# Attention-output row loads for the O projection split by row tile, with the projection's waits and the per-segment semaphore count adjusted

A Trainium2 kernel in raw Bass, reviewed for correctness before it was run.

## The reference

~~~python
import numpy as np
import jax
import jax.numpy as jnp
def _softmax(x, axis=-1):
    return jax.nn.softmax(x, axis=axis)
def _gelu(x):
    return jax.nn.gelu(x, approximate=True)
def _silu(x):
    return jax.nn.silu(x)
def _sigmoid(x):
    return jax.nn.sigmoid(x)
def _layernorm(x, axis=-1, eps=1e-05):
    m = jnp.mean(x, axis=axis, keepdims=True)
    v = jnp.var(x, axis=axis, keepdims=True)
    return (x - m) / jnp.sqrt(v + eps)
def _scatter_add(tgt, idx, src, axis=0):
    return tgt.at[idx].add(src)
def _segment_sum(src, seg, n):
    return jax.ops.segment_sum(src, seg, n)
kernel_name = 'mk_xattn_ffn_d1_seqx_r2_876ec2'
def setup_inputs(seed: int=0):
    np.random.seed(seed)
    _w = jnp.asarray
    def _rec_inputs():
        import jax
        import jax.numpy as jnp
        _rk = jax.random.key(seed)
        x = -0.0002928 + 1 * jax.random.normal(jax.random.fold_in(_rk, 1), (4, 1024, 512), jnp.float32)
        _lenS = 1024 - jax.random.randint(jax.random.fold_in(_rk, 7), (4,), 0, max(1, 1024 // 4) + 1, jnp.int32)
        _lenS2 = 2048 - jax.random.randint(jax.random.fold_in(_rk, 8), (4,), 0, max(1, 2048 // 4) + 1, jnp.int32)
        _ctx_1024P = jax.random.normal(jax.random.fold_in(_rk, 11), (4, 16, 512), jnp.float32)
        _ctx_1024c = jax.random.dirichlet(jax.random.fold_in(_rk, 511), 0.3 * jnp.ones((16,), jnp.float32), (4, 2048))
        _ctx_1024t = jnp.einsum('bsk,bkd->bsd', _ctx_1024c, _ctx_1024P)
        _ctx_1024t = _ctx_1024t * jax.lax.rsqrt(jnp.mean(jnp.square(_ctx_1024t)) + 1e-12) * 0.953939
        ctx_1024 = -1.39393e-06 + 0.999914 * (_ctx_1024t + 0.3 * jax.random.normal(jax.random.fold_in(_rk, 611), (4, 2048, 512), jnp.float32))
        _validS = jnp.arange(1024)[None, :] < _lenS[:, None]
        _validS2 = jnp.arange(2048)[None, :] < _lenS2[:, None]
        _causal = jnp.tril(jnp.ones((1024, 1024), dtype=bool))
        mask_BxS_bf1 = jnp.ones((4, 1024), dtype=bool)
        return (x, ctx_1024, mask_BxS_bf1)
    x, ctx_1024, mask_BxS_bf1 = _rec_inputs()
    def _L0_xattn_setup():
        import jax, jax.numpy as jnp
        import numpy as np
        NUM_HEADS = 16
        TOKEN_DIM = 512
        D_HEAD = TOKEN_DIM // NUM_HEADS
        def masked_softmax(scores, mask):
            scores = jnp.clip(scores, -50.0, 50.0)
            exp_scores = jnp.exp(scores)
            if mask is not None:
                exp_scores = jnp.where(mask, exp_scores, 0.0)
            denom = jnp.sum(exp_scores, axis=-1, keepdims=True)
            denom = jnp.where(denom <= 0.0, 1.0, denom)
            return exp_scores / denom
        key = jax.random.key(seed)
        ks = jax.random.split(key, 8)
        B, Sq, Sk = (2, 1024, 1024)
        scale = 1.0 / np.sqrt(TOKEN_DIM)
        return {'Q': jax.random.normal(ks[0], (B, Sq, TOKEN_DIM), dtype=jnp.float32), 'K': jax.random.normal(ks[1], (B, Sk, TOKEN_DIM), dtype=jnp.float32), 'V': jax.random.normal(ks[2], (B, Sk, TOKEN_DIM), dtype=jnp.float32), 'mask': jnp.ones((B, Sq), dtype=bool), 'W_q': jax.random.normal(ks[3], (TOKEN_DIM, TOKEN_DIM), dtype=jnp.float32) * scale, 'W_k': jax.random.normal(ks[4], (TOKEN_DIM, TOKEN_DIM), dtype=jnp.float32) * scale, 'W_v': jax.random.normal(ks[5], (TOKEN_DIM, TOKEN_DIM), dtype=jnp.float32) * scale, 'W_o': jax.random.normal(ks[6], (TOKEN_DIM, TOKEN_DIM), dtype=jnp.float32) * scale}
    _L0_xattn_all = _L0_xattn_setup()
    _L0_xattn_in = {k: v for k, v in _L0_xattn_all.items() if k in ('W_q', 'W_k', 'W_v', 'W_o')}
    del _L0_xattn_all
    def _L0_ffn_setup():
        import jax, jax.numpy as jnp
        import numpy as np
        INT8_MAX = 127.0
        def _absmax_scale(x, axes):
            amax = jnp.max(jnp.abs(x), axis=axes, keepdims=True)
            return jnp.maximum(amax, 1e-12) / INT8_MAX
        key = jax.random.key(seed)
        k1, k2 = jax.random.split(key)
        lhs = jax.random.normal(k1, (4, 4096, 512), dtype=jnp.float32)
        rhs = jax.random.normal(k2, (512, 512), dtype=jnp.float32)
        return {'lhs': lhs, 'rhs': rhs}
    _L0_ffn_all = _L0_ffn_setup()
    _L0_ffn_in = {k: v for k, v in _L0_ffn_all.items() if k in ('rhs',)}
    del _L0_ffn_all
    return {'x': x, 'ctx_1024': ctx_1024, 'mask_BxS_bf1': mask_BxS_bf1, 'L0_xattn_W_q': _L0_xattn_in['W_q'], 'L0_xattn_W_k': _L0_xattn_in['W_k'], 'L0_xattn_W_v': _L0_xattn_in['W_v'], 'L0_xattn_W_o': _L0_xattn_in['W_o'], 'L0_ffn_rhs': _L0_ffn_in['rhs']}
def reference(x, ctx_1024, mask_BxS_bf1, L0_xattn_W_q, L0_xattn_W_k, L0_xattn_W_v, L0_xattn_W_o, L0_ffn_rhs):
    import jax
    import jax.numpy as jnp
    def _L0_xattn_ref(Q, K, V, mask, W_q, W_k, W_v, W_o):
        import jax, jax.numpy as jnp
        import numpy as np
        NUM_HEADS = 16
        TOKEN_DIM = 512
        D_HEAD = TOKEN_DIM // NUM_HEADS
        def masked_softmax(scores, mask):
            scores = jnp.clip(scores, -50.0, 50.0)
            exp_scores = jnp.exp(scores)
            if mask is not None:
                exp_scores = jnp.where(mask, exp_scores, 0.0)
            denom = jnp.sum(exp_scores, axis=-1, keepdims=True)
            denom = jnp.where(denom <= 0.0, 1.0, denom)
            return exp_scores / denom
        B = Q.shape[0]
        q = (Q @ W_q.T).reshape(B, -1, NUM_HEADS, D_HEAD).transpose(0, 2, 1, 3)
        k = (K @ W_k.T).reshape(B, -1, NUM_HEADS, D_HEAD).transpose(0, 2, 1, 3)
        v = (V @ W_v.T).reshape(B, -1, NUM_HEADS, D_HEAD).transpose(0, 2, 1, 3)
        scores = jnp.einsum('bhqd,bhkd->bhqk', q, k) / np.sqrt(D_HEAD)
        m = mask[:, None, :, None] if mask is not None else None
        attn = masked_softmax(scores, m)
        out = jnp.einsum('bhqk,bhkd->bhqd', attn, v)
        out = out.transpose(0, 2, 1, 3).reshape(B, -1, NUM_HEADS * D_HEAD)
        return out @ W_o.T
    def _L0_ffn_ref(lhs, rhs):
        import jax, jax.numpy as jnp
        import numpy as np
        INT8_MAX = 127.0
        def _absmax_scale(x, axes):
            amax = jnp.max(jnp.abs(x), axis=axes, keepdims=True)
            return jnp.maximum(amax, 1e-12) / INT8_MAX
        lhs_scale = _absmax_scale(lhs, (2,))
        rhs_scale = _absmax_scale(rhs, (0,))
        q_lhs = jnp.clip(jnp.round(lhs / lhs_scale), -INT8_MAX, INT8_MAX).astype(jnp.int8)
        q_rhs = jnp.clip(jnp.round(rhs / rhs_scale), -INT8_MAX, INT8_MAX).astype(jnp.int8)
        acc = jax.lax.dot_general(q_lhs, q_rhs, (((2,), (0,)), ((), ())), preferred_element_type=jnp.int32)
        return acc.astype(jnp.float32) * lhs_scale * rhs_scale
    x = x + _L0_xattn_ref(_layernorm(x, axis=-1), ctx_1024, ctx_1024, mask_BxS_bf1, L0_xattn_W_q, L0_xattn_W_k, L0_xattn_W_v, L0_xattn_W_o)
    x = x + _L0_ffn_ref(_layernorm(x, axis=-1), L0_ffn_rhs)
    return x
_drawn_inputs = setup_inputs
def setup_inputs(seed=0):
    import zlib
    import numpy as np
    out = dict(_drawn_inputs(seed))
    spreads = {}
    factors = {}
    for name, (base, spread) in spreads.items():
        noise = np.random.default_rng([zlib.crc32(name.encode()), seed]).standard_normal(out[name].shape)
        drawn = base * np.exp(spread * noise) if base else spread * noise
        out[name] = jnp.asarray(drawn.astype(out[name].dtype))
    for name, factor in factors.items():
        out[name] = (out[name] * factor).astype(out[name].dtype)
    return out
~~~

## The kernel before

This version passed the check below.

Parts that the change does not touch are left out, as marked.

~~~python
import math
from contextlib import ExitStack
import concourse.bass as bass
from concourse import mybir
F32, F32R, BF16, U8, I32 = mybir.dt.float32, mybir.dt.float32r, mybir.dt.bfloat16, mybir.dt.uint8, mybir.dt.int32
ALU, ACT, AX = mybir.AluOpType, mybir.ActivationFunctionType, mybir.AxisListType
B, SQ, SK, D, H = 4, 1024, 2048, 512, 16
DH = D // H
G = 4
P = 128
KC = D // P
QB = 512
KT = SK // P
STEPS = 2 * KT
LAG = 2
RING = 4
CTX_HALF = 256
ROWS = 256
EPS = 1e-5
ROUND = 1.5 * 2 ** 23
CLIP = 50.0
SAFE_NORMS = 0.96 * CLIP * CLIP * DH
CREDIT = 1
THIRDS = 3
BOTH = {
# ... lines 26 to 38 left out
FIRST_BATCH = {
# ... lines 40 to 43 left out
ENDING = {
# ... lines 45 to 49 left out
ENDING_LAST = {
# ... lines 51 to 87 left out
PIECES = "KVXQOTFNRU"
SOON = "KQXNOF"
STAGE_C = ("O", "T", "F", "orows", "load_xr", "quant", "whole", "out")
AHEAD = (("load_raw", 2), ("split", 2))
PER_BATCH = ("N", "bound", "flag")
DIRECT, DIRECT_LAST = (15,), (14, 15)
D_BANK = 6
ROW_TILES = 12
ROW_EVENTS = ("O", "norm", "quant", "whole", "T", "F", "add")
ROW_PAIRS = (
# ... lines 98 to 101 left out
ROWS_AT = {event: {row[e]: n for n, row in enumerate(ROW_PAIRS)} for e, event in enumerate(ROW_EVENTS)}
# ... lines 103 to 110 left out
D_BEFORE = order_of_the_bank()
ROW_LOADS = {0: 0, 1: 5, 2: 5, 3: 5, 4: 1, 5: 1, 6: 7, 7: 7, 8: 2, 9: 2, 10: 6, 11: 6}
# ... lines 113 to 133 left out
    def pieces(self, slot):
        return [p for p in self.at(slot) if p[0] in PIECES]
    def count(self, *kinds):
        return sum(p[0] in kinds and not (p[0] in "VO" and p[-1]) for slot in range(STEPS) for p in self.at(slot))
    def has(self, *event):
        return sum(p == event for slot in range(STEPS) for p in self.at(slot))
    def opens(self, p):
        return self.part == 0 and (p[0] == "Q" or p[1] == 0)
    def tiles(self):
        out = []
        for slot in range(STEPS):
            for p in self.pieces(slot):
                if p[0] not in "VO" or p[-1] == 0:
                    out.append(p[:-1] if p[0] in "VO" else p)
        return out
    def nth(self, *tile):
        ended = [p[:-1] if p[0] in "VO" else p for slot in range(STEPS) for p in self.pieces(slot) if p[0] not in "VO" or p[-1] == THIRDS - 1]
        return ended.index(tile) + 1
    def adds_to(self, qb, kt):
        return sum(self.adds[:qb]) + max(self.added[qb].index(kt), 1)
SEGMENTS = []
for rows in ([(1, 0, 0, 0, -1, c) for c in range(G)], [(1, 1, 0, int(c > 0), 0, c) for c in range(G)],
             [(1, 1, 1, 1, b, c) for b in range(1, B - 1) for c in range(G)],
             [(0, 1, 0, 1, B - 1, c) for c in range(G)], [(0, 0, 0, 1, B, G)]):
    for row in rows:
        SEGMENTS.append(Segment(len(SEGMENTS), *row))
FIRST_B, FIRST_C = (min(s for s, g in enumerate(SEGMENTS) if on(g)) for on in (lambda g: g.b, lambda g: g.c))
for before, segment in zip(SEGMENTS, SEGMENTS[1:]):
    segment.before = before
EVACUATED = {"K": "lo_done", "Q": "lo_done", "X": "lo_done", "V": "v_copied", "O": "x1_done", "T": "qT_copied", "F": "y_scaled",
             "N": "norms_read", "R": "scale_copied", "U": "rhs_copied"}
class Tile:
    def __init__(self, seg, key, bank, done, before):
        self.s, self.key, self.bank = seg.s, key, bank
        self.freed = EVACUATED[key[0]]
        self.done = done
        self.before = before
def lay_out_tiles():
    last, table, ring = {}, {}, 0
    for seg in SEGMENTS:
        done, turn = {}, 0
        for key in seg.tiles():
            if not seg.b:
                bank = ring % 7
                ring += 1
            elif seg.a and key[0] in "VO":
                bank = D_BANK
            else:
                bank = 4 + turn % 2
                turn += 1
            freed = EVACUATED[key[0]]
            done[freed] = done.get(freed, 0) + (2 if key[0] == "N" else 1)
            table[seg.s, key] = last[bank] = Tile(seg, key, bank, done[freed], last.get(bank))
    return table
TILES = lay_out_tiles()
LAST_ALONE = {this.bank: this for this in TILES.values() if not SEGMENTS[this.s].b}
LAST_BOTH = {this.bank: this for this in TILES.values() if SEGMENTS[this.s].b}
STAGED = 12
COUNTS = {
    **{f"x_loaded{n}": (lambda g, n=n: 16 * (g.has("load_x", n) + g.has("load_x", n + 2) + (g.s == 0))) for n in range(2)},
    "raw_loaded0": lambda g: 16 * g.has("load_raw", 2), "raw_loaded1": lambda g: 16 * (g.has("load_raw", 1) + (g.s == 0)),
    "orows_loaded": (0, 0, 32), "xr_loaded": (0, 0, 32),
    **{f"k_loaded{n}": (lambda g: 64 * g.b * (1 + g.final)) for n in range(4)},
    **{f"v_loaded{n}": (lambda g: 16 * g.b * (1 + g.final)) for n in range(4)},
    "q_loaded0": (0, 64, 0), "q_loaded1": (0, 64, 0),
    **{f"{part}_stored{n}": (lambda seg, n=n: 0 if not seg.a else 16 * STAGED // 4 if not seg.b else 16 * STAGED // 2 if n < 2 else 0)
       for part in ("hi", "lo") for n in range(4)},
    "v_stored": (64, 0, 0), "o_stored": (0, 64, 0), "y_stored": (0, 0, 32),
    "bound_gathered": lambda g: 16 * g.count("bound"),
    "denoms_spread": (0, 32, 0), "recips_stored": (0, 32, 0), "recips_loaded": (0, 32, 0),
    "scores_full": (0, 64, 0), "step_summed": (0, 32, 0), "acc_summed": lambda g: g.b * sum(len(steps) > 0 for steps in g.direct), "denoms_full": (0, 2, 0),
    "tile_full": lambda g: len(g.tiles()),
    "squared": lambda g: g.count("K", "Q"),
    "exp_done": (0, 64, 0), "ctx_hi_done": lambda g: g.count("split"), "hi_done": lambda g: g.count("K", "Q", "X"),
    "v_copied": lambda g: g.count("V"), "qT_copied": lambda g: g.count("T"), "scale_copied": lambda g: g.count("R"), "rhs_copied": lambda g: g.count("U"),
    "denoms_copied": (0, 2, 0), "sums_copied": (0, 2, 0),
    "norms_read": lambda g: 2 * g.count("N"), "bound_ready": lambda g: g.count("bound"), "flag_ready": lambda g: g.count("flag"),
    "add_done": lambda g: g.b * sum(g.adds), "ctx_split": lambda g: g.count("split"), "lo_done": lambda g: g.count("K", "Q", "X"),
    "recips_ready": (0, 2, 0),
    "dve_chain": lambda g: 2 * g.count("stats", "O") + 4 * g.count("quant"), "var_ready": lambda g: g.count("stats", "O"), "xn_ready": lambda g: g.count("apply"),
    "x1_done": lambda g: g.count("O"), "rounded": lambda g: g.count("quant"), "q8_ready": lambda g: g.count("whole"), "y_scaled": lambda g: g.count("F"),
    "probs_ready": (0, 64, 0), "maxed": lambda g: g.count("K", "Q"), "folded": lambda g: sum(not g.opens(p) for slot in range(STEPS) for p in g.pieces(slot) if p[0] in "KQ"),
    "rstd_ready": lambda g: g.count("stats", "O"), "y_added": lambda g: g.count("F"),
    "attn_normed": (0, 2, 0), "attn_hi": (0, 2, 0), "attn_split": (0, 2, 0),
}
class Counter:
    def __init__(self, sems, s):
        self.sems, self.s = sems, s
    def per(self, name, seg):
        if callable(COUNTS[name]):
            return COUNTS[name](seg)
        a, b, c = COUNTS[name]
        return a * seg.a + b * seg.b + c * seg.c
    def wait_alone(self, eng, name, k):
        self.wait(eng, name, k)
        eng.sem_inc(self.sems["waits_alone"], 1)
    def wait(self, eng, name, k):
        value = CREDIT + sum(self.per(name, g) for g in SEGMENTS[:self.s]) + k
        if value >= 1:
            eng.wait_ge(self.sems[name], value)
def program(nc, x, ctxT, mask, wqT, wkT, wvT, woT, rhsT, out):
    es = ExitStack()
    with es:
        def sb(name, shape, dt=F32):
            return es.enter_context(nc.sbuf_tensor(name, shape, dt))
        def pb(name, shape, dt=F32):
            return es.enter_context(nc.psum_tensor(name, shape, dt))
        def sem(name):
            return es.enter_context(nc.semaphore(name))
        k_parts = nc.dram_tensor("k_parts", (B * G, 2, P, SK), F32).ap()
        q_parts = nc.dram_tensor("q_parts", (B * G, 2, P, SQ), F32).ap()
        v_parts = nc.dram_tensor("v_parts", (B * G, P, KT, P), F32).ap()
        o_parts = nc.dram_tensor("o_parts", (B * G, 2, P, SQ), F32).ap()
        recip_row = nc.dram_tensor("recip_row", (G, QB), F32).ap()
        w_hi = {n: sb(f"w{n}_hi", [P, KC, D], F32R) for n in "qkvo"}
        w_lo = {n: sb(f"w{n}_lo", [P, KC, D], F32R) for n in "qkvo"}
        rhs_q = sb("rhs_q", [P, KC, D], BF16)
        rhs_scale = sb("rhs_scale", [P, D])
        ident = sb("ident", [P, P])
        ident_bf = sb("ident_bf", [P, P], BF16)
        ones = sb("ones", [P, DH])
        mask_u8 = sb("mask_u8", [P, B * SQ // P], U8)
        mask_f = sb("mask_f", [P, B * SQ // P])
# ... lines 257 to 265 left out
        ctx_lo = sb("ctx_lo", [P, KC, CTX_HALF], F32R)
        stage_hi = sb("stage_hi", [P, 2, ROWS], F32R)
        stage_lo = sb("stage_lo", [P, 2, ROWS], F32R)
        v_stage = sb("v_stage", [P, D])
        row_hi = sb("row_hi", [P, KC, ROWS], F32R)
        row_lo = sb("row_lo", [P, KC, ROWS], F32R)
        x_in = sb("x_in", [P, D])
        xr = sb("xr", [P, D])
# ... lines 274 to 293 left out
        norms = sb("norms", [H, 2])
        squares = sb("squares", [P, 2, ROWS], BF16)
        kmax = sb("kmax", [P, KC, P], BF16)
        qmax = sb("qmax", [P, KC, P], BF16)
# ... lines 298 to 332 left out
        CHUNKS = [slice(0, 2), slice(2, KC)]
        WIDTHS = [slice(0, P), slice(P, 2 * P), slice(2 * P, D)]
# ... lines 335 to 338 left out
        NCONST = 6
# ... lines 340 to 344 left out
        LAST = (B - 2) * SQ // P
        NROWS, FULL = 2 * SQ // P, ROW_TILES
# ... lines 347 to 358 left out
        def f_qT(n):
            return (raw[:, 2 + n % 2, :].bitcast(BF16) if n < FULL else end_bf[:, 1, n % 4, :]).rearrange("p (k t) -> p k t", k=KC)
        f_hi, f_lo = (w[:, :, :].rearrange("p k t -> p (k t)")[:, 0:QB] for w in (row_hi, row_lo))
        f_names = [f"{name}{n}" for name, count in (("x_loaded", 2), ("x_last", 4), ("y_stored", 2)) for n in range(count)] + [f"rows_loaded{n}" for n in range(8)] + \
            ["o_full", "x1_done", "chain", "var_ready", "rstd_ready", "shifted", "applied", "inv_ready", "rounded", "q8_ready", "t_full", "qT_copied", "f_full",
# ... lines 364 to 401 left out
        def copy_turned(act, n, src):
# ... lines 403 to 405 left out
            nc.scalar.copy(f_qT(n), src[:, 0:QB // 2].bitcast(BF16).rearrange("p (k t) -> p k t", k=KC)).then_inc(fs["qT_copied"], 1)
        def turn_rows(pe, n, dst):
            pe.wait_ge(fs["q8_ready"], n + 1)
            for kc in range(KC):
                last = nc.tensor.transpose(dst[:, 0:QB // 2].bitcast(BF16)[:, kc * P:(kc + 1) * P], f_q8(n)[:, kc * P:(kc + 1) * P], ident_bf[:, :])
            last.then_inc(fs["t_full"], 1)
        def feed_forward(pe, n, dst):
            pe.wait_ge(fs["qT_copied"], n + 1)
            for kc in range(KC):
                last = nc.tensor.matmul(dst, f_qT(n)[:, kc, :], rhs_q[:, kc, :], start=(kc == 0), stop=(kc == KC - 1))
            last.then_inc(fs["f_full"], 1)
        def power_rows(pool, n):
# ... lines 418 to 432 left out
        def load_o_rows(sp, block, heads, cols, done):
            j, at = (B - 2 + block // 2) * G, block % 2 * QB
            for part in range(2):
                sp.dma_start(f_rows[block][part][:, heads, cols].bitcast(F32),
                             o_parts[j + heads.start:j + heads.stop, part, :, at + cols.start:at + cols.stop].rearrange("g p t -> p g t")) \
                    .then_inc(fs[done], 16)
        def last_rows_sync(sp):
# ... lines 440 to 447 left out
            at_end.wait_alone(sp, "o_stored", -64)
        def keep_warm(dst, count):
            for _ in range(count):
                nc.tensor.matmul(dst[:, 0:P], ident[:, :], ident[:, :], start=True, stop=True)
        def last_rows_tensor(pe):
            at_end.wait(pe, "exp_done", 0)
# ... lines 454 to 499 left out
            def low(n):
                dve.wait_ge(fs["hi_done"], n + 1)
                nc.vector.tensor_tensor(f_lo[:, n * P:(n + 1) * P], sums[:, n * P:(n + 1) * P], f_hi[:, n * P:(n + 1) * P].bitcast(F32), ALU.subtract) \
                    .then_inc(fs["lo_done"], 1)
            for n in range(count):
                dve.wait_ge(fs["inverted"], n + 1)
                nc.vector.tensor_tensor(sums[:, n * P:(n + 1) * P], wsum[:, n * P:(n + 1) * P], denoms[:, n * P:(n + 1) * P], ALU.mult) \
                    .then_inc(fs["normed"], 1)
                if n:
                    low(n - 1)
            low(count - 1)
            for n in range(FULL, NROWS + 3):
                if n < NROWS:
                    residual(dve, link, n, scores[:, n % 4, :])
                if FULL < n <= NROWS:
                    dve.wait_ge(fs["applied"], n - FULL)
                    quantise(dve, link, n - 1)
                if n < NROWS:
                    dve.wait_ge(fs["rstd_ready"], n + 1)
                    nc.vector.tensor_scalar(one(f_var, n), one(f_rstd, n), f_mean_var[:, n % 4, 0:1], -1.0, ALU.mult, ALU.mult).then_inc(fs["shifted"], 1)
                if n >= FULL + 3:
                    scale_rows(dve, n - 3, (dsum, wsum[:, :])[n % 2])
            dve.wait_ge(fs["y_scaled"], NROWS)
            nc.vector.tensor_tensor(f_n(NROWS - 1), f_n(NROWS - 1), f_x1(NROWS - 1), ALU.add).then_inc(fs["last_added"], 1)
        def last_rows_gpsimd(pool):
            for n in range(FULL, NROWS + 2):
                if n < NROWS:
                    power_rows(pool, n)
                if n >= FULL + 3:
                    add_rows(pool, nc.gpsimd.tensor_tensor, n - 3)
        def load_k(eng, j, quarter):
            src = k_parts[j, :, :, quarter * 4 * P:(quarter + 1) * 4 * P]
            for part in range(2):
                for twice in range(2):
                    at = 64 * twice + 32 * part
                    eng.dma_start(k_stack[at:at + DH, quarter, :, :].bitcast(F32),
                                 src[part].rearrange("(h d) t -> d h t", d=DH)).then_inc(sems[f"k_loaded{quarter}"], 16)
        def load_q(eng, j, qb, half=None):
            src, at = q_parts[j, :, :, qb * QB:(qb + 1) * QB], qb if half is None else half
            for r in range(4):
                eng.dma_start(q_stack[DH * r:DH * r + DH, at, :, :].bitcast(F32),
                             src[r // 2].rearrange("(h d) t -> d h t", d=DH)).then_inc(sems[f"q_loaded{at}"], 16)
        @block.sync
        def _(sp):
            def load_weight(w, src):
                sp.dma_start(staging[w], src).then_inc(w_loaded[w], 16)
            for n, chunks in enumerate(CHUNKS):
                sp.dma_start(raw[:, chunks, :], ctxT[0, :, chunks, 0:CTX_HALF]).then_inc(first_raw[n], 16)
            sp.dma_start(staging["k"][:, :, WIDTHS[2]], wkT[:, :, WIDTHS[2]]).then_inc(first_wk[2], 16)
            for n in names:
                sp.sem_inc(sems[n], CREDIT)
            sp.sem_inc(sems["raw_loaded0"], 16)
            sp.dma_start(Buffers(SEGMENTS[0], 1).raw, ctxT[0, :, :, CTX_HALF:2 * CTX_HALF]).then_inc(sems["raw_loaded1"], 16)
            load_weight("v", wvT)
            def load_last():
                sp.dma_start(rhs_raw[:, :, :], rhsT).then_inc(rhs_loaded, 16)
                sp.dma_start(mask_u8[:, :], mask).then_inc(mask_loaded, 16)
            def load_v(j, quarter):
                sp.dma_start(v_sb[:, 4 * quarter:4 * quarter + 4, :], v_parts[j, :, 4 * quarter:4 * quarter + 4, :]) \
                    .then_inc(sems[f"v_loaded{quarter}"], 16)
            def load_orows(b, c):
                for part, dst in ((0, row_hi), (1, row_lo)):
                    sp.dma_start(dst[:, :, :].bitcast(F32),
                                 o_parts[(b - 1) * G:b * G, part, :, c * ROWS:(c + 1) * ROWS].rearrange("g p t -> p g t")) \
                        .then_inc(sems["orows_loaded"], 16)
            def all_parts_stored(ct, *others):
                for n in [f"{part}_stored{n}" for part in ("hi", "lo") for n in range(4)] + list(others):
                    ct.wait_alone(sp, n, 0)
            def chain(seg, ct, slot):
                for first, k, on in ((0, 0, seg.prev and seg.b), (KT, 1, seg.b)):
                    if not on:
                        continue
                    if slot == first + (1 if seg.final else 2):
                        ct.wait_alone(sp, "denoms_copied", k)
                        sp.dma_start(den_c[:, :], denoms[0:P:DH, :]).then_inc(sems["denoms_spread"], 16)
                    if slot == first + 4:
                        ct.wait_alone(sp, "recips_ready", k)
                        sp.dma_start(recip_row.rearrange("h (a j) -> (h a) j", j=G * QB // P), recip_c[:, :]).then_inc(sems["recips_stored"], 16)
                    if slot == first + 5:
                        ct.wait_alone(sp, "recips_stored", 16 * k)
                        sp.dma_start(denoms[:, :], recip_row[:, None, :].broadcast_to((G, DH, QB))) \
                            .then_inc(sems["recips_loaded"], 16)
                    if slot == first + 14 and not (k and seg.final and seg.part == G - 1):
                        ct.wait_alone(sp, "attn_split", k)
                        of = seg if k else seg.before
                        g, qb = of.halves[1 - k]
                        o_hi, o_lo = o_split(seg, k)
                        for part, src in ((0, o_hi.bitcast(F32)), (1, o_lo.bitcast(F32) if seg.final else o_lo)):
                            sp.dma_start(o_parts[of.batch * G + g, part, :, qb * QB:(qb + 1) * QB], src).then_inc(sems["o_stored"], 16)
            def final_steps(seg, ct):
                c = seg.part
                for slot in range(STEPS):
                    chain(seg, ct, slot)
                    half, step = divmod(slot, KT)
                    i = 2 * c + half
                    j, (j_next, qb_next) = (B - 1) * G + i % G, ((B - 1) * G + (i + 1) % G, (i + 1) // G)
                    if slot == 5 and c == 0:
                        load_o_rows(sp, 0, slice(0, G), slice(P, QB), "rows_loaded5")
                    if step == (5 if i in (0, 2 * 2 + 1) else 2):
                        if i == 0:
                            all_parts_stored(ct, "v_stored")
                        ct.wait_alone(sp, "scores_full", 2 * KT * half)
                        load_k(sp, j, 3)
                    if slot == 28 and c == 0:
                        ct.wait_alone(sp, "o_stored", 0)
                        ct.wait_alone(sp, "tile_full", 0)
                        load_o_rows(sp, 1, slice(0, G), slice(0, 2 * P), "rows_loaded1")
                    if slot == 12 and c == 1:
                        load_o_rows(sp, 1, slice(0, G), slice(2 * P, QB), "rows_loaded7")
                    if slot == 18 and c == 2:
                        ct.wait_alone(sp, "o_stored", 0)
                        sp.wait_ge(fs["o_full"], 4)
                        load_o_rows(sp, 2, slice(0, G), slice(0, 2 * P), "rows_loaded2")
                    if slot == 28 and c == 2:
                        load_o_rows(sp, 2, slice(0, G), slice(2 * P, QB), "rows_loaded6")
                    if slot == 22 and c == 3:
                        ct.wait_alone(sp, "o_stored", 0)
                        sp.wait_ge(fs["o_full"], 8)
                        load_o_rows(sp, 3, slice(0, 2), slice(0, QB), "rows_loaded3")
                    if step == (5 if i == 0 else 3):
                        ct.wait_alone(sp, "step_summed", KT * half)
                        load_v(j, 3)
                    if i + 1 < 2 * G:
                        if step == 8:
                            load_q(sp, j_next, qb_next, (i + 1) % 2)
                        for quarter in range(3):
# ... lines 626 to 643 left out
            def iteration(seg, ct):
# ... lines 645 to 647 left out
                for slot in range(STEPS):
                    chain(seg, ct, slot)
                    for p in seg.at(slot):
# ... lines 651 to 659 left out
                        elif kind == "load_xr":
                            ct.wait_alone(sp, "y_added", t)
                            sp.dma_start(xr[:, :], x[(j - G) * 2 + t, :, :]).then_inc(sems["xr_loaded"], 16)
                        elif kind == "out":
                            ct.wait_alone(sp, "y_added", t + 1)
# ... lines 665 to 707 left out
                    for p in seg.pieces(slot):
# ... lines 709 to 711 left out
                        if kind in "KQ":
                            if kind == "K":
                                m, dst, width, at = p[2], k_parts, CTX_HALF, c * 2 * CTX_HALF + p[1] * CTX_HALF
                            else:
                                m, dst, width, at = p[1], q_parts, ROWS, c * ROWS
                            hi, lo, n, _ = stage_of(seg, stage)
                            for part, ready, src, stored in ((0, "hi_done", hi, f"hi_stored{n}"), (1, "lo_done", lo, f"lo_stored{n}")):
                                ct.wait_alone(sp, ready, seen_hi)
                                sp.dma_start(dst[(b + 1) * G + m, part, :, at:at + width], src.bitcast(F32)).then_inc(sems[stored], 16)
                            stage += 1
                        if kind == "V" and p[3] == THIRDS - 1:
# ... lines 723 to 740 left out
        def _(pe):
            pe.wait_ge(const_made, NCONST)
            keep_warm(wsum[:, :], 12)
            def three_passes(dst, stat, mov, third, by_chunk=False):
                (sh, sl), (mh, ml) = stat, mov
                todo = [(kc, s, m) for kc in range(KC) for s, m in ((sh, mh), (sl, mh), (sh, ml))]
                size = len(todo) // THIRDS
                lo, hi = (0, len(todo)) if third is None else (third * size, (third + 1) * size)
                for n in range(lo, hi):
                    kc, s, m = todo[n]
                    if by_chunk and n in (0, len(todo) // 2):
                        pe.wait_ge(first_ctx_split, 2 * n // len(todo) + 1)
                        pe.wait_ge(first_wk_split, 1)
                    last = nc.tensor.matmul(dst, s(kc), m(kc), start=(n == 0), stop=(n == len(todo) - 1))
                return last
            def freed(tile_before):
# ... lines 757 to 759 left out
            def body(seg, ct):
# ... lines 761 to 813 left out
                        ct.wait(pe, "exp_done", 2 * m + 2)
                        ct.wait(pe, "probs_ready", 2 * m + 2)
                        for h in range(G):
                            last = nc.tensor.matmul(dsum[DH * h:DH * h + DH, :], ones[:, :], probs[:, m % RING, h, :], start=False, stop=(m == direct[-1]))
                    if direct:
                        last.then_inc(sems["denoms_full"], 1)
                def bank_free(user):
                    kind, n = D_BEFORE.get(user, ("", 0))
                    if kind == "denoms":
                        ct.wait(pe, "denoms_copied", n - 2 * seg.part)
                    elif kind:
                        pe.wait_ge(fs[{"O": "x1_done", "T": "qT_copied", "F": "y_scaled"}[kind]], n + 1)
                    elif seg.final:
                        freed(last_d[0])
                def piece(slot, p):
                    kind = p[0]
                    key = p[:-1] if kind in "VO" else p
                    this = TILES[seg.s, key]
                    dst = bank_of(seg, key)
                    third = p[-1] if kind in "VO" else None
                    if not third:
                        if this.before:
                            freed(this.before)
                        if this.bank == D_BANK:
                            if seg.b:
                                ct.wait(pe, "denoms_copied", int(slot > KT))
                            last_d[0] = this
                    ctx = Buffers(seg, p[1]) if kind in "KVX" else None
                    very_first = seg.s == 0 and p == ("K", 0, 0)
                    if seg.s == 0 and kind == "K" and p[1] == 0:
                        pe.wait_ge(first_wk_split, min(p[2] + 1, 3))
                    elif seg.s == 0 and kind in "KVQ":
                        pe.wait_ge(w_done, "KVQ".index(kind) + 1)
                    if kind == "K":
                        _, hf, m = p
                        if not very_first:
                            ct.wait(pe, "ctx_split", hf + 1)
                        cols = slice(m * P, (m + 1) * P)
                        last = three_passes(dst[:, 0:CTX_HALF],
                                            (lambda kc: w_hi["k"][:, kc, cols], lambda kc: w_lo["k"][:, kc, cols]),
                                            (lambda kc: ctx.hi[:, kc, :], lambda kc: ctx.lo[:, kc, :]), third, very_first)
                    elif kind == "V":
                        _, hf, t, _h = p
                        ct.wait(pe, "ctx_split", hf + 1)
                        rows = slice(t * P, (t + 1) * P)
                        last = three_passes(dst,
                                            (lambda kc: ctx.hi[:, kc, rows], lambda kc: ctx.lo[:, kc, rows]),
                                            (lambda kc: w_hi["v"][:, kc, :], lambda kc: w_lo["v"][:, kc, :]), third)
                    elif kind == "X":
                        ct.wait(pe, "xn_ready", p[1] + 1)
                        for kc in range(KC):
                            last = nc.tensor.transpose(dst[:, kc * P:(kc + 1) * P], ctx.x_in[:, kc * P:(kc + 1) * P], ident[:, :])
                        rows_x[0] = this
                    elif kind == "Q":
                        m = p[1]
                        freed(rows_x[0])
                        cols = slice(m * P, (m + 1) * P)
                        last = three_passes(dst[:, 0:ROWS],
                                            (lambda kc: w_hi["q"][:, kc, cols], lambda kc: w_lo["q"][:, kc, cols]),
                                            (lambda kc: row_hi[:, kc, :], lambda kc: row_lo[:, kc, :]), third)
                    elif kind == "O":
                        ct.wait(pe, "orows_loaded", 32)
                        rows = slice(p[1] * P, (p[1] + 1) * P)
                        last = three_passes(dst,
                                            (lambda kc: row_hi[:, kc, rows], lambda kc: row_lo[:, kc, rows]),
                                            (lambda kc: w_hi["o"][:, kc, :], lambda kc: w_lo["o"][:, kc, :]), third)
                    elif kind == "T":
                        ct.wait(pe, "q8_ready", p[1] + 1)
                        for kc in range(KC):
                            last = nc.tensor.transpose(dst[:, 0:QB // 2].bitcast(BF16)[:, kc * P:(kc + 1) * P],
                                                       q8[:, kc * P:(kc + 1) * P], ident_bf[:, :])
                    elif kind == "F":
                        ct.wait(pe, "qT_copied", p[1] + 1)
                        for kc in range(KC):
                            last = nc.tensor.matmul(dst, qT[:, kc, :], rhs_q[:, kc, :], start=(kc == 0), stop=(kc == KC - 1))
                    elif kind == "N":
                        ct.wait(pe, "maxed", seg.count("K", "Q"))
                        for m in range(KC):
                            nc.tensor.matmul(dst[0:H, 0:P], head_sum[:, m, :], kmax[:, m, :], start=(m == 0), stop=(m == KC - 1))
                        for m in range(KC):
                            last = nc.tensor.matmul(dst[0:H, P:2 * P], head_sum[:, m, :], qmax[:, m, :], start=(m == 0), stop=(m == KC - 1))
                    elif kind == "R":
                        pe.wait_ge(diag_ready, KC)
                        for c in range(KC):
                            last = nc.tensor.matmul(dst[:, c * P:(c + 1) * P], ones_sq, scale_diag[:, c * P:(c + 1) * P], start=True, stop=True)
                    else:
                        c = p[1]
                        pe.wait_ge(rhs8_ready, c + 1)
                        for kc in range(KC):
                            last = nc.tensor.transpose(dst[:, 0:QB // 2].bitcast(BF16)[:, kc * P:(kc + 1) * P],
                                                       rhs_q8[c][:, kc * P:(kc + 1) * P], ident_bf[:, :])
                    if third is None or third == THIRDS - 1:
                        last.then_inc(sems["tile_full"], 1)
                def final_scores(n):
                    half, kt = divmod(n, KT)
                    if kt == 0:
                        ct.wait(pe, f"q_loaded{half}", 64)
                    if kt % 4 == 0:
                        ct.wait(pe, f"k_loaded{kt // 4}", 64 * (half + 1))
                    for pair in range(2):
                        if seg.part == 0 and n == 0:
                            ct.wait(pe, "exp_done", pair - 1)
                        elif seg.part == 0 and n == 1 and pair == 0:
                            freed(LAST_BOTH[4])
                            freed(LAST_BOTH[5])
                        else:
                            ct.wait(pe, "exp_done", 2 * n + pair - 2)
                        for h in range(2):
                            last = nc.tensor.matmul(score_banks(seg, n, pair)[:, h, :], k_stack[:, kt // 4, 2 * pair + h, (kt % 4) * P:(kt % 4 + 1) * P],
                                                    q_stack[:, half, 2 * pair + h, :], start=True, stop=True)
                        last.then_inc(sems["scores_full"], 1)
                def final_rows(pair):
                    n = row_tile(seg, pair, "O")
                    if n is not None:
                        pe.wait_ge(fs[f"rows_loaded{ROW_LOADS[n]}"], 32)
                        bank_free(("O", n))
                        hi, lo = f_rows[n // 4]
                        rows = slice(n % 4 * P, (n % 4 + 1) * P)
                        three_passes(dsum, (lambda kc: hi[:, kc, rows], lambda kc: lo[:, kc, rows]),
                                     (lambda kc: w_hi["o"][:, kc, :], lambda kc: w_lo["o"][:, kc, :]), None).then_inc(fs["o_full"], 1)
                    n = row_tile(seg, pair, "T")
                    if n is not None:
                        bank_free(("T", n))
# ... lines 937 to 976 left out
        def _(act):
# ... lines 978 to 995 left out
            def body(seg, ct):
# ... lines 997 to 1027 left out
                def evacuate(p):
# ... lines 1029 to 1035 left out
                    if kind in "KQ":
                        to, _, n, before = stage_of(seg, stage)
                        ct.wait(act, f"hi_stored{n}", 16 * before)
                        ct.wait(act, "lo_done", max(hi - 1, 0))
                        nc.scalar.copy(to, src[:, 0:ROWS]).then_inc(sems["hi_done"], 1)
                        ct.wait(act, "hi_done", hi + 1)
                        ct.wait(act, "maxed", stage - 1)
# ... lines 1043 to 1045 left out
                    elif kind == "X":
                        nc.scalar.copy(row_hi[:, :, p[1] % 2 * P:(p[1] % 2 + 1) * P], src.rearrange("p (k t) -> p k t", k=KC)).then_inc(sems["hi_done"], 1)
                        hi += 1
                    elif kind == "V":
# ... lines 1050 to 1115 left out
        def _(dve):
# ... lines 1117 to 1169 left out
            def body(seg, ct):
# ... lines 1171 to 1184 left out
                def row_work(p):
# ... lines 1186 to 1224 left out
                    if kind in "KQ":
# ... lines 1226 to 1233 left out
                        ct.wait(dve, f"lo_stored{n}", 16 * before)
                        nc.vector.tensor_tensor(to, src[:, 0:ROWS], staged_hi.bitcast(F32), ALU.subtract) \
                            .then_inc(sems["lo_done"], 1)
                        if not opens:
# ... lines 1238 to 1242 left out
                    elif kind == "X":
                        ct.wait(dve, "hi_done", lo + 1)
                        cols = slice(t % 2 * P, (t % 2 + 1) * P)
                        nc.vector.tensor_tensor(row_lo[:, :, cols], src.rearrange("p (k t) -> p k t", k=KC),
                                                row_hi[:, :, cols].bitcast(F32), ALU.subtract).then_inc(sems["lo_done"], 1)
                        lo += 1
                    elif kind == "O":
                        ct.wait(dve, "tile_full", full)
                        ct.wait(dve, "xr_loaded", 16 * (t + 1))
                        row = ((seg.batch - 1) * G + seg.part) * 2 + t
                        nc.vector.scalar_tensor_tensor(xr[:, :], src, mask_f[:, row:row + 1], xr[:, :], ALU.mult, ALU.add) \
# ... lines 1254 to 1398 left out
def kernel(**inputs):
# ... lines 1400 to 1414 left out
    args = {n: nc.dram_tensor(n, a.shape, mybir.dt.from_np(a.dtype), kind="ExternalInput").ap() for n, a in arrays.items()}
    y = nc.dram_tensor("y", (B * SQ // P, P, D), F32, kind="ExternalOutput").ap()
# ... lines 1417 to 1420 left out
~~~

## The change

The stage that projects attention output through `W_o` loads 256 rows per segment into `row_hi` and `row_lo`. The change cuts each load into two 128-row pieces, issued in the order the projection uses them. The first O tile can then start once its own high and low pieces have landed, while the second tile's pieces are still on their way. The semaphore `orows_loaded` now counts four transfers per segment, and each O tile waits for its own share.

~~~diff
--- before.py
+++ after.py
@@ -191,9 +191,9 @@
 STAGED = 12
 COUNTS = {
     **{f"x_loaded{n}": (lambda g, n=n: 16 * (g.has("load_x", n) + g.has("load_x", n + 2) + (g.s == 0))) for n in range(2)},
     "raw_loaded0": lambda g: 16 * g.has("load_raw", 2), "raw_loaded1": lambda g: 16 * (g.has("load_raw", 1) + (g.s == 0)),
-    "orows_loaded": (0, 0, 32), "xr_loaded": (0, 0, 32),
+    "orows_loaded": (0, 0, 64), "xr_loaded": (0, 0, 32),
     **{f"k_loaded{n}": (lambda g: 64 * g.b * (1 + g.final)) for n in range(4)},
     **{f"v_loaded{n}": (lambda g: 16 * g.b * (1 + g.final)) for n in range(4)},
     "q_loaded0": (0, 64, 0), "q_loaded1": (0, 64, 0),
     **{f"{part}_stored{n}": (lambda seg, n=n: 0 if not seg.a else 16 * STAGED // 4 if not seg.b else 16 * STAGED // 2 if n < 2 else 0)
@@ -557,12 +557,13 @@
             def load_v(j, quarter):
                 sp.dma_start(v_sb[:, 4 * quarter:4 * quarter + 4, :], v_parts[j, :, 4 * quarter:4 * quarter + 4, :]) \
                     .then_inc(sems[f"v_loaded{quarter}"], 16)
             def load_orows(b, c):
-                for part, dst in ((0, row_hi), (1, row_lo)):
-                    sp.dma_start(dst[:, :, :].bitcast(F32),
-                                 o_parts[(b - 1) * G:b * G, part, :, c * ROWS:(c + 1) * ROWS].rearrange("g p t -> p g t")) \
-                        .then_inc(sems["orows_loaded"], 16)
+                for t in range(ROWS // P):
+                    for part, dst in ((0, row_hi), (1, row_lo)):
+                        sp.dma_start(dst[:, :, t * P:(t + 1) * P].bitcast(F32),
+                                     o_parts[(b - 1) * G:b * G, part, :, c * ROWS + t * P:c * ROWS + (t + 1) * P].rearrange("g p t -> p g t")) \
+                            .then_inc(sems["orows_loaded"], 16)
             def all_parts_stored(ct, *others):
                 for n in [f"{part}_stored{n}" for part in ("hi", "lo") for n in range(4)] + list(others):
                     ct.wait_alone(sp, n, 0)
             def chain(seg, ct, slot):
@@ -871,9 +872,9 @@
                         last = three_passes(dst[:, 0:ROWS],
                                             (lambda kc: w_hi["q"][:, kc, cols], lambda kc: w_lo["q"][:, kc, cols]),
                                             (lambda kc: row_hi[:, kc, :], lambda kc: row_lo[:, kc, :]), third)
                     elif kind == "O":
-                        ct.wait(pe, "orows_loaded", 32)
+                        ct.wait(pe, "orows_loaded", 32 * (p[1] + 1))
                         rows = slice(p[1] * P, (p[1] + 1) * P)
                         last = three_passes(dst,
                                             (lambda kc: row_hi[:, kc, rows], lambda kc: row_lo[:, kc, rows]),
                                             (lambda kc: w_hi["o"][:, kc, :], lambda kc: w_lo["o"][:, kc, :]), third)
~~~

## The check

The check is the build for the chip, then a run in the instruction-level simulator with its race detector on. The run must end, and the outputs must be finite and agree with the reference within bounds. The ways it can end:

A. it passes
B. a data race: two accesses to the same memory (SBUF, PSUM or DRAM) that nothing orders, a PSUM bank conflict among them
C. a semaphore race: a wait that different increments can meet, or an increment or clear that is not ordered with a wait and can change what the wait sees
D. deadlock or hang: instructions wait on each other for ever, whether the build finds the cycle, the simulator stops, or the run times out
E. NaN or inf turns up in an output or on the way
F. wrong values: finite, but they differ from the reference by more than the check allows
G. a read of memory that was never written or still holds another tile's data, or an access out of bounds
H. the build refuses the kernel: no space, an operand or instruction that the hardware rules do not allow, or a check of the builder such as low-precision accumulation
I. the chip stops the program with an error

## The review, before the run

**Shapes and addresses.** `row_hi` and `row_lo` are `[P, KC, ROWS]` with `ROWS = 256` and `P = 128`, so `ROWS // P = 2`. Each piece writes `[:, :, t*128:(t+1)*128]`, and its source columns `c*ROWS + t*P` match. Together the pieces cover exactly the old transfer. Each run is 512 bytes. `load_o_rows` already issues column slices of the same form and bitcast. Safe.

**Totals.** Four transfers of 16 make 64, and `"orows_loaded": (0, 0, 64)` agrees. There are eight segments with `c` set (batches 1 and 2, four parts each). The bases are therefore 1, 65, 129 and so on, counting `CREDIT`. The waits are base+32 for tile 0 and base+64 for tile 1. Every increment is issued and nothing waits above the total, so no hang.

**Reuse of `row_hi`/`row_lo`.** The loads stay in the same place in the sync stream, behind the same waits. Before its tile 1, PE waits for all 64. Any later X evacuation ordered after O tile 1 is therefore also after all four transfers. The next segment's loads cannot mix with these.

**O tile 0 against the transfers.** PE reads `row_hi[:, kc, 0:128]` and `row_lo[:, kc, 0:128]`. The sync queue writes them with the first two transfers. The only order between them is `ct.wait(pe, "orows_loaded", 32 * (p[1] + 1))`, which is base+32 for tile 0.

`load_orows` issues all four transfers back to back with no wait between them, and all four do `.then_inc(sems["orows_loaded"], 16)`. While PE waits for +32, up to +64 is in flight from unordered transfers. Call them hi0, lo0, hi1 and lo1. The +32 can come from hi0+lo0, but also from hi0+hi1 or hi1+lo1. It can also come from partial counts of all four.

The Trainium skill's "DMA: Bandwidth & Descriptors" page says completion is not FIFO per issuing engine. It also warns that transfers in flight sharing one semaphore let a later one's engine completions fill an earlier one's count. Being issued first does not make hi0 and lo0 the ones counted.

The old code was sound because its two transfers totalled 32 and the wait was for 32, the complete sum. For tile 1 the new wait is again the complete sum and is sound. Only the intermediate threshold is ambiguous.

**How the rest of the kernel treats this.**
- `first_raw[n]` gives each of two back-to-back chunk loads its own semaphore.
- `rows_loaded5`, `rows_loaded1` and `rows_loaded7` separate pieces of the final rows.
- `k_loaded{quarter}` has four transfers and waits for all 64. In the final segments the second set is issued only after `scores_full`.
- `xr_loaded` does use `16 * (t + 1)`, but load `t` first waits for `y_added` at `t`, so only one transfer is outstanding.

None of the visible code waits for part of what is in flight on one semaphore. The new tile-0 wait would be the first.

**How it would show.** If the simulator lands the transfers in issue order, the values are right and tile 0 reads written data. The detector can still see a wait at base+32 that hi1 or lo1 can help to meet, because neither is ordered with that wait. The natural report is a semaphore race. A data race on `row_hi`/`row_lo` columns 0:128 is the consequence and could be the form reported. If the detector took same-queue transfers as ordered, the version would pass.

**Other points.** PSUM tiles, matmul start/stop flags and numerics are unchanged. The final-row path uses its own semaphores and is not affected.

**Least trust:** the tile-0 wait for 32 of 64 on one shared semaphore.

A 12%, B 11%, C 72%, D 1%, E 1%, F 1%, G 1%, H 1%, I 0%

Forecast: C

## The result

The version failed with a semaphore race.

~~~text
SemaphoreRace: PE (I-7190) waits for semaphore $104 orows_loaded >= 33, which can be met by SP (I-1278) (incremented it to 17), SP (I-1279) (incremented it to 33) and also by SP (I-1280) (incremented it to 49), SP (I-1281) (incremented it to 65): on hardware the wait may pass after either.
~~~

## The repair

A later version passed the same check. Against the failing version:

~~~diff
--- before.py
+++ after.py
@@ -186,19 +186,19 @@
             table[seg.s, key] = last[bank] = Tile(seg, key, bank, done[freed], last.get(bank))
     return table
 TILES = lay_out_tiles()
 LAST_ALONE = {this.bank: this for this in TILES.values() if not SEGMENTS[this.s].b}
 LAST_BOTH = {this.bank: this for this in TILES.values() if SEGMENTS[this.s].b}
 STAGED = 12
 COUNTS = {
     **{f"x_loaded{n}": (lambda g, n=n: 16 * (g.has("load_x", n) + g.has("load_x", n + 2) + (g.s == 0))) for n in range(2)},
     "raw_loaded0": lambda g: 16 * g.has("load_raw", 2), "raw_loaded1": lambda g: 16 * (g.has("load_raw", 1) + (g.s == 0)),
-    "orows_loaded": (0, 0, 64), "xr_loaded": (0, 0, 32),
+    "orows_loaded0": (0, 0, 32), "orows_loaded1": (0, 0, 32), "xr_loaded": (0, 0, 32),
     **{f"k_loaded{n}": (lambda g: 64 * g.b * (1 + g.final)) for n in range(4)},
     **{f"v_loaded{n}": (lambda g: 16 * g.b * (1 + g.final)) for n in range(4)},
     "q_loaded0": (0, 64, 0), "q_loaded1": (0, 64, 0),
     **{f"{part}_stored{n}": (lambda seg, n=n: 0 if not seg.a else 16 * STAGED // 4 if not seg.b else 16 * STAGED // 2 if n < 2 else 0)
        for part in ("hi", "lo") for n in range(4)},
     "v_stored": (64, 0, 0), "o_stored": (0, 64, 0), "y_stored": (0, 0, 32),
     "bound_gathered": lambda g: 16 * g.count("bound"),
     "denoms_spread": (0, 32, 0), "recips_stored": (0, 32, 0), "recips_loaded": (0, 32, 0),
     "scores_full": (0, 64, 0), "step_summed": (0, 32, 0), "acc_summed": lambda g: g.b * sum(len(steps) > 0 for steps in g.direct), "denoms_full": (0, 2, 0),
@@ -556,19 +556,19 @@
                 sp.dma_start(mask_u8[:, :], mask).then_inc(mask_loaded, 16)
             def load_v(j, quarter):
                 sp.dma_start(v_sb[:, 4 * quarter:4 * quarter + 4, :], v_parts[j, :, 4 * quarter:4 * quarter + 4, :]) \
                     .then_inc(sems[f"v_loaded{quarter}"], 16)
             def load_orows(b, c):
                 for t in range(ROWS // P):
                     for part, dst in ((0, row_hi), (1, row_lo)):
                         sp.dma_start(dst[:, :, t * P:(t + 1) * P].bitcast(F32),
                                      o_parts[(b - 1) * G:b * G, part, :, c * ROWS + t * P:c * ROWS + (t + 1) * P].rearrange("g p t -> p g t")) \
-                            .then_inc(sems["orows_loaded"], 16)
+                            .then_inc(sems[f"orows_loaded{t}"], 16)
             def all_parts_stored(ct, *others):
                 for n in [f"{part}_stored{n}" for part in ("hi", "lo") for n in range(4)] + list(others):
                     ct.wait_alone(sp, n, 0)
             def chain(seg, ct, slot):
                 for first, k, on in ((0, 0, seg.prev and seg.b), (KT, 1, seg.b)):
                     if not on:
                         continue
                     if slot == first + (1 if seg.final else 2):
                         ct.wait_alone(sp, "denoms_copied", k)
@@ -867,19 +867,19 @@
                         rows_x[0] = this
                     elif kind == "Q":
                         m = p[1]
                         freed(rows_x[0])
                         cols = slice(m * P, (m + 1) * P)
                         last = three_passes(dst[:, 0:ROWS],
                                             (lambda kc: w_hi["q"][:, kc, cols], lambda kc: w_lo["q"][:, kc, cols]),
                                             (lambda kc: row_hi[:, kc, :], lambda kc: row_lo[:, kc, :]), third)
                     elif kind == "O":
-                        ct.wait(pe, "orows_loaded", 32 * (p[1] + 1))
+                        ct.wait(pe, f"orows_loaded{p[1]}", 32)
                         rows = slice(p[1] * P, (p[1] + 1) * P)
                         last = three_passes(dst,
                                             (lambda kc: row_hi[:, kc, rows], lambda kc: row_lo[:, kc, rows]),
                                             (lambda kc: w_hi["o"][:, kc, :], lambda kc: w_lo["o"][:, kc, :]), third)
                     elif kind == "T":
                         ct.wait(pe, "q8_ready", p[1] + 1)
                         for kc in range(KC):
                             last = nc.tensor.transpose(dst[:, 0:QB // 2].bitcast(BF16)[:, kc * P:(kc + 1) * P],
                                                        q8[:, kc * P:(kc + 1) * P], ident_bf[:, :])
~~~

## Why

**The fault.** `load_orows` issues four transfers back to back, in the order high tile 0, low tile 0, high tile 1, low tile 1. All four end in `.then_inc(sems["orows_loaded"], 16)`, and nothing waits between them. PE guards O tile 0 with `ct.wait(pe, "orows_loaded", 32 * (p[1] + 1))`, which is half of what is in flight on that semaphore.

**The arithmetic of the message.** `sp.sem_inc(sems[n], CREDIT)` starts the semaphore at 1. `Counter.wait` adds `CREDIT`, the totals of all earlier segments, and `k`. For tile 0 of the first segment that does this work, the earlier total is 0, so the value is 1 + 0 + 32 = 33.

No other O tile's wait gives 33. Tile 1 of that segment gives 65, and tile 0 of the next gives 1 + 64 + 32 = 97. The wait is issued again for each third of an O tile, so PE (I-7190) is one of the waits of that first tile 0.

SP (I-1278) to SP (I-1281) take the semaphore to 17, 33, 49 and 65, which are the four transfers of the first call. The first two are the ones tile 0 needs. The message says I-1280 and I-1281, the tile-1 transfers, can also help to meet the wait. The number 33 counts 32 arrivals and does not say whose they are.

**Why the version before passed.** Two transfers gave 32 and the wait was for 32, so the threshold could be met only when both were complete. The new tile-1 wait for 64 is again the complete sum. Only the intermediate value is ambiguous.

**The repair.** Three edits act together:

- `.then_inc(sems[f"orows_loaded{t}"], 16)` gives each row tile its own semaphore, so tile-1 transfers no longer raise the one that tile 0 waits on.
- `ct.wait(pe, f"orows_loaded{p[1]}", 32)` waits for the whole amount on that semaphore: the high and the low piece, 16 each.
- The `COUNTS` entry is split into two of `(0, 0, 32)`. The counter needs this for its base values, since each new semaphore now receives 32 per such segment.

This is a cure. Each wait value now equals everything outstanding on its semaphore, so reaching it means that exactly the needed transfers have landed. The split load and its overlap are kept. The diff changes nothing else, and the shapes, slices and source columns of the transfers are the same in the failing and the passing version.

**What is not settled.** The tool reported one race, at the first such segment. The tile-0 waits of the later segments have the same form, but no report for them is shown. Whether the failing version's values would have come out right in the simulator is not shown either. Returning to one wait for 64 before tile 0 should also remove the ambiguity, at the cost of the overlap (not run).

## On a chip

Harm is possible on a chip, though no chip run is shown. The Trainium skill's "DMA: Bandwidth & Descriptors" page says that the engines of one transfer finish independently, and reports stale partitions on trn2 when two transfers in flight shared a semaphore. Here engines running ahead into the tile-1 transfers could fill the count while others still owe tile-0 partitions, so tile 0's matmuls would read old bytes of `row_hi` or `row_lo` and give wrong sums.

## The review in hindsight

The forecast was right. The deciding step was setting the wait at base+32 against the +64 in flight: "Being issued first does not make hi0 and lo0 the ones counted." That is the message's own complaint, and the contrast with the old wait for the complete sum explains why the earlier version passed.

The review left open whether the detector would take same-queue transfers as ordered. The message settles that it does not for the increments that this wait counts.

One example is looser than the mechanism it cites. The review says the +32 can come from hi0+lo0, "but also from hi0+hi1 or hi1+lo1". By the cited page, an engine's increment lands only after that engine's earlier writes. If all four transfers are spread over the same 16 engines, which their 128-partition shape suggests, hi1 cannot finish whole with lo0 missing. The dangerous case on a chip is the review's last one, partial counts of all four: for instance, eight engines done with all four transfers and eight with none also gives 32. The message names whole transfers, but the forecast does not depend on this example.

## What to carry to other kernels

When one load is split into pieces so that a consumer can start early, check every wait against the total in flight on its semaphore. A wait for part of that total does not say which transfers have landed, even if they were issued in order on one queue. Give each piece that is waited for separately its own semaphore and wait for its full count, or make the issuing engine wait for the earlier piece's full count before it issues the next. In either case, check too that the next round's load on the same semaphore is issued only after that wait has passed or after the full count that it waits for has been waited for. Adjust any table that predicts the totals in the same change.
